# A change to a kernel

A Trainium2 kernel in raw Bass. Each change is traced through the code before it is run; then its result is given, and at the end why.

## The inputs

The reference program's inputs, by name, type and shape:

~~~text
x: float32 [2, 256, 128]
ctx_1024: float32 [2, 512, 128]
g_xattn: float32 [1]
g_ffn: float32 [1]
L0_xattn_Wq1: float32 [128, 512]
L0_xattn_Wk1: float32 [128, 512]
L0_xattn_Wv1: float32 [128, 512]
L0_xattn_Wk2: float32 [128, 512]
L0_xattn_Wv2: float32 [128, 512]
L0_xattn_Wo: float32 [512, 128]
L0_xattn_bo: float32 [128]
L0_ffn_gate_w: float32 [128, 8]
L0_ffn_gate_b: float32 [8]
L0_ffn_w1: float32 [8, 128, 512]
L0_ffn_b1: float32 [8, 512]
L0_ffn_w2: float32 [8, 512, 128]
L0_ffn_b2: float32 [8, 128]
L0_ffn_ws1: float32 [128, 512]
L0_ffn_bs1: float32 [512]
L0_ffn_ws2: float32 [512, 128]
L0_ffn_bs2: float32 [128]
~~~

## The kernel

This version passes the check below. Parts that the changes do not touch are left out, as marked.

~~~python
from contextlib import ExitStack
from math import log
import concourse.bass as bass
from concourse import mybir
F32 = mybir.dt.float32
F16 = mybir.dt.float16
ALU = mybir.AluOpType
ACT = mybir.ActivationFunctionType
AX_X = mybir.AxisListType.X
P = 128
B = 2
T1 = 256
T2 = 512
D = 128
HEADS = 8
DH = 64
INNER = HEADS * DH
PAIRS = HEADS // 2
KEYS = T1 + T2
KT = KEYS // P
QT = T1 // P
NT = B * QT
NH = B * HEADS
E = 8
NE = E + 1
HID = 512
HC = HID // P
NW = 6
WK2, WK1, WQ, WV2, WV1, WO = range(NW)
RING = 7
EORDER = [E] + list(range(E))
EPS = 1e-5
S_ACTV = 64.0
S_W = 1024.0
S_SCORE = S_ACTV * S_ACTV
SHIFT_ROW = S_SCORE
P_SCALE = S_ACTV
SHIFT_P = log(P_SCALE) * DH ** 0.5
NONE = -3.0e38
PICKED = 3.0e38
KT2 = 2
UPP = KT // KT2
NPAIR = B * PAIRS
NU = NPAIR * UPP
RINGP = 7
RINGE = 3
CHUNK0 = -(UPP + 1)
DOUBLE0 = 13
FFN0 = NU
NF = B * NE
STEPS = FFN0 + NF + 4
BIAS_STEP = 13
EARLY = 3
FSPLIT0 = FFN0 - EARLY
TAIL_O0, TAIL_O1, TAIL_WO, TAIL_X, TAIL_GATE, TAIL_COMB, TAIL_B2 = TAIL_STAGES = range(7)
TAIL_STEP = [dict(zip(TAIL_STAGES, (16, 17, 19, 22, 23, 25, 26))),
             dict(zip(TAIL_STAGES, (27, 27, 28, 30, 31, 33, 34)))]
def tail_of(s):
    return [(b, t) for b in range(B) for t in TAIL_STAGES if TAIL_STEP[b][t] == s]
def chunk_of(s):
    p, c = divmod(s - CHUNK0, UPP)
    return (p, c) if 0 <= p < NPAIR else None
def chunk_last(s):
    return chunk_of(s)[1] == 0 and s > CHUNK0
def shift_of(s):
    p, r = divmod(s + 1, UPP)
    return p if r == 0 and 0 <= p < NPAIR else None
def values_of(s):
    if s >= NU + 1:
        return NH - 2 + s - (NU + 1) if s <= NU + 2 else None
    p, r = divmod(s - (UPP + 2), UPP)
    return 2 * p + r if p >= 0 and r < 2 and p < NPAIR - 1 else None
PRE = [(("tc", 0), 0), (("tx", 0), 2), (("k", 0, 0), 4), (("q", 0), 6)]
LATE = {
    -4: [(("k", 0, 1), 2)],
    -3: [(("q", 1), 7)],
    -1: [(("v", 0, 0), 6)],
    0: [(("k", 0, 2), 4), (("q", 2), 7)],
    1: [(("v", 0, 1), 6), (("v", 0, 2), 7)],
    2: [(("v", 0, 3), 4), (("v", 0, 4), 5)],
    3: [(("v", 0, 5), 6), (("k", 0, 3), 4)],
    4: [(("q", 3), 7), (("tc", 1), 4)],
    5: [(("k", 1, 0), 4)],
    6: [(("k", 1, 1), 4)],
    7: [(("v", 1, 0), 7), (("v", 1, 1), 4)],
    8: [(("k", 1, 2), 4)],
    9: [(("v", 1, 2), 7), (("v", 1, 3), 4)],
    10: [(("k", 1, 3), 4)],
    11: [(("v", 1, 4), 7), (("v", 1, 5), 4)],
}
PLACED = PRE + [it for s in sorted(LATE) for it in LATE[s]]
ITEMS = [it for it, _ in PLACED]
BANK = [bank for _, bank in PLACED]
NI = len(ITEMS)
WARM_START, WARM_LAYERNORM = 14, 9
def late_items(s):
    n = len(PRE) + sum(len(LATE[r]) for r in LATE if r < s)
    return list(range(n, n + len(LATE.get(s, []))))
def banks_of(n):
    return {BANK[n], BANK[n] + 1} if ITEMS[n][0] == "k" else {BANK[n]}
def before(n, banks):
    return max([m + 1 for m in range(n) if banks_of(m) & set(banks)], default=0)
def items_ready(*items):
    return max(ITEMS.index(it) for it in items) + 1
SPLIT_BEFORE = {1: [WK2, WK1], 2: [WQ]}
SPLIT_ORDER = [WK2, WK1, WQ, WV2, WV1, WO]
BY_POOL = [WV2, WV1, WO]
SPLIT_AT = {w: sum(1 for v in SPLIT_ORDER[:SPLIT_ORDER.index(w) + 1] if v not in BY_POOL) for w in SPLIT_ORDER}
def score_buf(u):
    return 0 if u < DOUBLE0 else (u - DOUBLE0 + 1) % 2
def score_before(u):
    return max([v + 1 for v in range(u) if score_buf(v) == score_buf(u)], default=0)
LO_LAST = NU - 1
HB = 3
SHARED_LO = range(NF - 1, NF)
def shared(k):
    return sum(1 for m in SHARED_LO if m < k)
def hi_count(k):
    return k + shared(k)
def hid_parts(k):
    return [(0, HC // 2), (HC // 2, HC)] if k in SHARED_LO else [(0, HC)]
def plan_misc():
    uses = []
# ... lines 124 to 129 left out
MISC = plan_misc()
def block_kernel(nc, x, ctx_in, g_xattn, g_ffn, Wq1, Wk1, Wv1, Wk2, Wv2, Wo, bo,
                 gate_w, gate_b, w1, b1, w2, b2, ws1, bs1, ws2, bs2, out):
    stack = ExitStack()
    with stack:
        def sb(name, shape, dt):
            return stack.enter_context(nc.sbuf_tensor(name, shape, dt))
        def sem(name):
            return stack.enter_context(nc.semaphore(name))
        x_sb = sb("x_sb", [P, NT, D], F32)
        prob = sb("prob", [P, RINGE, 2 * KT2 * T1], F32)
        xT = sb("xT", [P, 2, B * T1], F16)
        cT = sb("cT", [P, 2, B * T2], F16)
# ... lines 143 to 158 left out
        ones_row = sb("ones_row", [P, P], F16)
        shift = sb("shift", [P, 2, T1], F16)
# ... lines 161 to 203 left out
        banks = stack.enter_context(nc.psum_tensor("banks", [P, 8, 512], F32))
        def span(first, n):
            return banks[:, first:first + 2, :].rearrange("p a n -> p (a n)")[:, 0:n]
        def units(u):
            first = 2 + 2 * score_buf(u)
            return banks[:, first:first + 2, :]
        o_ps = banks[:, 6, 0:QT * (DH + 1)].rearrange("p (q d) -> p q d", q=QT)
        misc = banks[:, 7, :]
        def tail_bank(b, s):
            return banks[:, 6, :] if (b, s) == (1, TAIL_O1) else misc
# ... lines 214 to 219 left out
        consts = sem("consts")
# ... lines 221 to 228 left out
        item_ps = sem("item_ps")
        item_hi, item_lo = sem("item_hi"), sem("item_lo")
# ... lines 231 to 234 left out
        shift_done = sem("shift_done")
# ... lines 236 to 261 left out
        def ring_a(w):
            n = SPLIT_ORDER.index(w)
            return ring[:, n // 2, n % 2, :]
        def ring_f(j):
            return ring[:, (3 + j) % RING]
        def wait_split(engine, w):
            if w in BY_POOL:
                engine.wait_ge(wp_lo, BY_POOL.index(w) + 1)
            else:
                engine.wait_ge(w_lo, SPLIT_AT[w])
        def ctx_cols(b, t):
            return slice(b * T2 + t * P, b * T2 + (t + 1) * P)
        def item_out(n):
            kind = ITEMS[n][0]
            return span(BANK[n], KEYS) if kind == "k" else banks[:, BANK[n], :]
# ... lines 277 to 279 left out
            def load_a(w):
                dst = ring_a(w)
                if w == WO:
                    sp.dma_start(dst.rearrange("p (c n) -> p c n", n=D),
                                 Wo.rearrange("(c p) n -> p c n", p=P)).then_inc(ld_w[w], 16)
                else:
                    sp.dma_start(dst, w_d[w]).then_inc(ld_w[w], 16)
# ... lines 287 to 324 left out
        def _(pool):
            n = 0
            def link(ins):
                nonlocal n
                n += 1
                ins.then_inc(pool_chain, 1)
                pool.wait_ge(pool_chain, n)
            nc.gpsimd.memset(c_mhalf[:, :], -0.5).then_inc(consts, 1)
            link(nc.gpsimd.memset(ident[:, :], 0.0))
            nc.gpsimd.affine_select(out=ident[:, :], in_=ident[:, :], compare_op=ALU.not_equal, fill=1.0,
                                    base=0, pattern=[[-1, P]], channel_multiplier=1).then_inc(consts, 1)
            pool.wait_ge(consts, 2)
            link(nc.gpsimd.memset(pick_q[:, :, :], 0.0))
            for half in range(2):
                link(nc.gpsimd.affine_select(out=pick_q[:, :, :], in_=pick_q[:, :, :], compare_op=ALU.not_equal,
                                             fill=1.0 / SHIFT_ROW, base=-DH * half, pattern=[[-1, QT], [0, P]],
                                             channel_multiplier=1))
            nc.gpsimd.memset(nmax[:, :, :], 0.0).then_inc(consts, 1)
            nc.gpsimd.memset(ones_row[:, :], SHIFT_ROW).then_inc(consts, 1)
            pool.wait_ge(var_ready, 1)
            nc.gpsimd.tensor_tensor(rstd[:, 0:NT], vare[:, 0:NT], c_mhalf[:, 0:NT], ALU.pow).then_inc(rstd_ready, 1)
            pool.wait_ge(rstd_ready, 1)
            nc.gpsimd.memset(v_hi[:, :, :, DH:DH + 1], S_ACTV).then_inc(consts, 1)
            link(nc.gpsimd.memset(c_sw[:, :], S_W))
            link(nc.gpsimd.memset(c_e[:, :], 2.718281828459045))
            nc.gpsimd.memset(logit[:, :, :], NONE).then_inc(consts, 1)
            nc.gpsimd.memset(pick8[:, :, :], NONE).then_inc(consts, 1)
            nc.gpsimd.memset(comb[:, :, :], 1.0).then_inc(consts, 1)
            def early_hi(j):
                pool.wait_ge(ld_f[j], 32)
                nc.gpsimd.tensor_tensor(wf[:, 0, EORDER[j], :, :].rearrange("p a n -> p (a n)"),
                                        ring_f(j).rearrange("p a n -> p (a n)"),
                                        c_sw[:, :].broadcast_to([P, 2 * 512]), ALU.mult).then_inc(e_hi, 1)
            def early_scaled(j):
                src = ring_f(j).rearrange("p a n -> p (a n)")
                pool.wait_ge(e_hi, j + 1)
                nc.gpsimd.tensor_tensor(src, src, c_sw[:, :].broadcast_to([P, 2 * 512]), ALU.mult).then_inc(e_scaled, 1)
            def early_lo(j):
                pool.wait_ge(e_scaled, j + 1)
                nc.gpsimd.tensor_tensor(wf[:, 1, EORDER[j], :, :].rearrange("p a n -> p (a n)"),
                                        ring_f(j).rearrange("p a n -> p (a n)"),
                                        wf[:, 0, EORDER[j], :, :].rearrange("p a n -> p (a n)"),
                                        ALU.subtract).then_inc(e_lo, 1)
            def lo_by_pool(w):
                n = BY_POOL.index(w)
                pool.wait_ge(wp_hi, n + 1)
                pool.wait_ge(wp_scaled, n + 1)
                nc.gpsimd.tensor_tensor(wa[:, 1, w, :], ring_a(w), wa[:, 0, w, :], ALU.subtract).then_inc(wp_lo, 1)
            def add_bias():
                pool.wait_ge(tanh_done, 1)
                pool.wait_ge(ld_bo, 16)
                link(nc.gpsimd.tensor_scalar(bo_sb[:, :], bo_sb[:, :], gates[:, 2:3], None, ALU.mult))
                pool.wait_ge(xn_ready, NT)
                for t in range(NT):
                    nc.gpsimd.tensor_tensor(x_sb[:, t, :], x_sb[:, t, :], bo_sb[:, :], ALU.add).then_inc(xb_done, 1)
# ... lines 380 to 385 left out
            def prob_lo(u):
                pool.wait_ge(ph_act, u + 1)
                nc.gpsimd.tensor_tensor(p_lo[:, u % RINGP, :, :].rearrange("p a n -> p (a n)"), prob[:, u % RINGE, :],
                                        p_hi[:, u % RINGP, :, :].rearrange("p a n -> p (a n)"),
                                        ALU.subtract).then_inc(pl_done, 1)
# ... lines 391 to 437 left out
        def _(act):
            def split_a(w):
                act.wait_ge(ld_w[w], 16)
                nc.scalar.activation(wa[:, 0, w, :], ring_a(w), ACT.Copy, scale=S_W).then_inc(w_hi, 1)
            def tanh_gates():
# ... lines 443 to 447 left out
                nc.scalar.activation(scales[:, 1:2], gates[:, 3:4], ACT.Copy, scale=1.0 / S_W).then_inc(scales_done, 1)
            def scaled_for_pool(w):
                act.wait_ge(ld_w[w], 16)
                nc.scalar.activation(wa[:, 0, w, :], ring_a(w), ACT.Copy, scale=S_W).then_inc(wp_hi, 1)
                act.wait_ge(wp_hi, BY_POOL.index(w) + 1)
                nc.scalar.activation(ring_a(w), ring_a(w), ACT.Copy, scale=S_W).then_inc(wp_scaled, 1)
            def item_of(n):
                item = ITEMS[n]
                for w in SPLIT_BEFORE.get(n, []):
                    split_a(w)
                act.wait_ge(item_ps, n + 1)
                src = item_out(n)
                kind = item[0]
                if kind == "tx":
                    dst, s = xT[:, 0, :], S_ACTV
                elif kind == "tc":
                    dst, s = cT[:, 0, item[1] * T2:(item[1] + 1) * T2], S_ACTV
                elif kind == "k":
                    _, b, p = item
                    dst, s = k_nat[:, 0, b, p, :], 1.0 / S_W
                elif kind == "q":
                    dst, s = q_nat[:, 0, :, item[1], :], 1.0 / S_W
                    src = src.rearrange("p (b n) -> p b n", b=B)
                else:
                    _, b, t = item
                    dst, s = v_hi[:, b * KT + t, :, 0:DH], 1.0 / S_W
                    src = src.rearrange("p (h d) -> p h d", d=DH)
                nc.scalar.activation(dst, src, ACT.Copy, scale=s).then_inc(item_hi, 1)
            for n in range(len(PRE)):
                if n == 2:
                    tanh_gates()
                item_of(n)
            scaled_for_pool(WV2)
            def exp_unit(u):
                act.wait_ge(score_ps, u + 1)
                if u >= RINGE:
                    act.wait_ge(pl_done, u - RINGE + 1)
                nc.scalar.activation(prob[:, u % RINGE, :], units(u).rearrange("p a n -> p (a n)"), ACT.Exp,
                                     scale=DH ** -0.5 / S_SCORE).then_inc(exp_done, 1)
            def make_hi(u):
                act.wait_ge(exp_done, u + 1)
                if u >= RINGP:
                    act.wait_ge(pv_ps, 2 * QT * ((u - RINGP) // UPP + 1))
                nc.scalar.activation(p_hi[:, u % RINGP, :, :].rearrange("p a n -> p (a n)"), prob[:, u % RINGE, :],
                                     ACT.Copy).then_inc(ph_act, 1)
            def normal_rows(b):
                act.wait_ge(rstd_ready, 2 + b)
                for t in range(QT * b, QT * b + QT):
                    nc.scalar.activation(xn[:, t, :], acc[:, t, :], ACT.Identity, bias=away[:, 1, t:t + 1],
                                         scale=rstd[:, NT + t:NT + t + 1]).then_inc(xn_ready, 1)
            def combine(b):
                act.wait_ge(gate_sum, b + 1)
                tiles = slice(QT * b, QT * b + QT)
                for t in range(QT * b, QT * b + QT):
                    nc.scalar.activation(comb[:, t, 0:E], first[:, t, :], ACT.Identity,
                                         scale=gtop[:, t, 0:1]).then_inc(comb_part, 1)
                act.wait_ge(comb_part, QT * (b + 1))
                nc.scalar.activation(comb_s[:, tiles, :], comb[:, tiles, :], ACT.Identity,
                                     scale=scales[:, 1:2]).then_inc(comb_ready, 1)
            for i in range(CHUNK0, STEPS):
                items = late_items(i)
                if i == -2:
                    scaled_for_pool(WV1)
                if i == -1:
                    scaled_for_pool(WO)
                for b in range(B):
                    if i == TAIL_STEP[b][TAIL_X]:
                        normal_rows(b)
                    if i == TAIL_STEP[b][TAIL_COMB]:
                        combine(b)
                for b, s in tail_of(i - 1):
                    if s in (TAIL_O0, TAIL_O1):
                        act.wait_ge(misc_ps, MISC[(s, b)] + 1)
                        t = QT * b + s
                        nc.scalar.activation(oT[:, 0, t, :], tail_bank(b, s), ACT.Copy,
                                             scale=S_ACTV).then_inc(misc_hi, 1)
                    if s == TAIL_X:
                        act.wait_ge(misc_ps, MISC[(s, b)] + 1)
                        nc.scalar.activation(x2h[:, 0, b * T1:(b + 1) * T1], misc[:, 0:T1], ACT.Copy,
                                             scale=S_ACTV).then_inc(misc_hi, 1)
                if 0 <= i < NU:
                    exp_unit(i)
                for n in items[0:1]:
                    item_of(n)
                if 0 <= i < NU:
                    make_hi(i)
                for n in items[1:]:
                    item_of(n)
                k = i - FFN0
                if 0 <= k < NF:
                    e = EORDER[k % NE]
                    if k < 2:
                        act.wait_ge(pl_done, NU - 2 + k)
                    else:
                        act.wait_ge(hl_done, k - 1)
                        if shared(k - 1) > 0:
                            act.wait_ge(hd_done, shared(k - 1))
                    for c in range(HC):
                        act.wait_ge(h_ps, HC // 2 * k + c // 2 + 1)
                        nc.scalar.activation(hid[:, k % 2, c * T1:(c + 1) * T1],
                                             span(2 * (k % 2), HC * T1)[:, c * T1:(c + 1) * T1], ACT.Gelu,
                                             bias=b1T[:, e * HC + c:e * HC + c + 1],
                                             scale=1.0 / (S_ACTV * S_W)).then_inc(gelu_done, 1)
                j = i - FSPLIT0
                if EARLY <= j < NE:
# ... lines 553 to 555 left out
        def _(dve):
            n_chain = 0
            n_mhi = 0
            def mark(ins):
                nonlocal n_chain
                n_chain += 1
                ins.then_inc(dve_chain, 1)
            def settle():
                dve.wait_ge(dve_chain, n_chain)
            def link(ins):
                mark(ins)
                settle()
            def row_statistics(src, first, tiles):
                for t in range(tiles):
                    mark(nc.vector.bn_stats(stats[:, first + t, :], src[:, t, :]))
                settle()
                for t in range(tiles):
                    last = nc.vector.bn_aggr(mv[:, first + t, :], stats[:, first + t, :])
                    if first > 0 and t == tiles - 1:
                        last.then_inc(var_ready, 1)
                    else:
                        mark(last)
                settle()
                if first > 0:
                    return
                nc.vector.tensor_scalar(vare[:, first:first + tiles], mv[:, first:first + tiles, 1], EPS, None,
                                        ALU.add).then_inc(var_ready, 1)
            def normalise_rows(src, first, tiles, phase):
                dve.wait_ge(rstd_ready, phase)
                for t in range(tiles):
                    nc.vector.tensor_scalar(xn[:, (first + t) % NT, :], src[:, t, :], mv[:, first + t, 0:1],
                                            rstd[:, first + t:first + t + 1], ALU.subtract,
                                            ALU.mult).then_inc(xn_ready, 1)
            def split_a(w):
                dve.wait_ge(w_hi, SPLIT_AT[w])
                nc.vector.scalar_tensor_tensor(out=wa[:, 1, w, :], in0=ring_a(w), scalar=S_W, in1=wa[:, 0, w, :],
                                               op0=ALU.mult, op1=ALU.subtract).then_inc(w_lo, 1)
            def item_of(n):
                item = ITEMS[n]
                if item[0] == "tx":
                    normalise_rows(x_sb, 0, NT, 1)
                for w in SPLIT_BEFORE.get(n, []):
                    split_a(w)
                dve.wait_ge(item_hi, n + 1)
                src = item_out(n)
                kind = item[0]
                if kind == "tx":
                    dst, hi, s = xT[:, 1, :], xT[:, 0, :], S_ACTV
                elif kind == "tc":
                    cols = slice(item[1] * T2, (item[1] + 1) * T2)
                    dst, hi, s = cT[:, 1, cols], cT[:, 0, cols], S_ACTV
                elif kind == "k":
                    _, b, p = item
                    dst, hi, s = k_nat[:, 1, b, p, :], k_nat[:, 0, b, p, :], 1.0 / S_W
                elif kind == "q":
                    dst, hi, s = q_nat[:, 1, :, item[1], :], q_nat[:, 0, :, item[1], :], 1.0 / S_W
                    src = src.rearrange("p (b n) -> p b n", b=B)
                else:
                    t = item[1] * KT + item[2]
                    dst, hi, s = v_lo[:, t, :, :], v_hi[:, t, :, 0:DH], 1.0 / S_W
                    src = src.rearrange("p (h d) -> p h d", d=DH)
                nc.vector.scalar_tensor_tensor(out=dst, in0=src, scalar=s, in1=hi, op0=ALU.mult,
                                               op1=ALU.subtract).then_inc(item_lo, 1)
# ... lines 619 to 621 left out
            for n in range(len(PRE)):
                item_of(n)
            def part_max(p, c):
                dve.wait_ge(max_ps, UPP * p + c + 1)
                if c < QT:
                    src, dst = banks[:, 0:2, :], part[:, p % 2, 0, :, c]
                else:
                    src, dst = banks[:, 0:2, :].rearrange("p h (q n) -> p h q n", q=QT), part[:, p % 2, 1, :, :]
                nc.vector.tensor_reduce(dst, src, AX_X, ALU.max).then_inc(part_done, 1)
            def whole_max(p):
                if p == 0:
                    dve.wait_ge(consts, 4)
                dve.wait_ge(part_done, UPP * (p + 1))
                nc.vector.tensor_reduce(nmax[:, p % 2, :].rearrange("p (h n) -> p h n", h=2)[:, :, 0:QT],
                                        part[:, p % 2, :, :, :].rearrange("p a h q -> p h q a"), AX_X, ALU.max,
                                        negate=True).then_inc(nmax_done, 1)
            def shift_out(p):
                dve.wait_ge(shift_ps, p + 1)
                if p >= 2:
                    dve.wait_ge(score_ps, UPP * (p - 1))
                nc.vector.scalar_tensor_tensor(
                    out=shift[:, p % 2, :].rearrange("p (q n) -> p q n", q=QT),
                    in0=banks[:, 0, 0:P].unsqueeze(1).broadcast_to([P, QT, P]), scalar=SHIFT_P * SHIFT_ROW,
                    in1=pick_q[:, :, :], op0=ALU.add, op1=ALU.mult).then_inc(shift_done, 1)
            def reciprocals(j):
                dve.wait_ge(pv_ps, QT * (j + 1))
                mark(nc.vector.reciprocal(rsum[:, j, :], o_ps[:, :, DH]))
            def normalise(j):
                b, h = divmod(j, HEADS)
                settle()
                nc.vector.tensor_tensor(o_sb[:, QT * b:QT * b + QT, h * DH:(h + 1) * DH], o_ps[:, :, 0:DH],
                                        rsum[:, j, :].unsqueeze(2).broadcast_to([P, QT, DH]),
                                        ALU.mult).then_inc(o_done, 1)
            def lo_of_misc(dst, hi, n, src=misc):
                nc.vector.scalar_tensor_tensor(out=dst, in0=src[:, 0:n], scalar=S_ACTV, in1=hi, op0=ALU.mult,
                                               op1=ALU.subtract).then_inc(misc_done, 1)
            def tail_first(b, s):
                tiles = slice(QT * b, QT * b + QT)
                if s == TAIL_COMB:
                    dve.wait_ge(gate_done, b + 1)
                    link(nc.vector.tensor_reduce(gsum[:, tiles], first[:, tiles, :], AX_X, ALU.add))
                    nc.vector.reciprocal(gtop[:, tiles, 0], gsum[:, tiles]).then_inc(gate_sum, 1)
            def tail(b, s):
                nonlocal n_mhi
                tiles = slice(QT * b, QT * b + QT)
                cols = slice(b * T1, (b + 1) * T1)
                dve.wait_ge(misc_ps, MISC[(s, b)] + 1)
                if s in (TAIL_O0, TAIL_O1, TAIL_X):
                    n_mhi += 1
                    dve.wait_ge(misc_hi, n_mhi)
                if s in (TAIL_O0, TAIL_O1):
                    t = QT * b + s
                    lo_of_misc(oT[:, 1, t, :], oT[:, 0, t, :], INNER, tail_bank(b, s))
                elif s == TAIL_WO:
                    dve.wait_ge(xb_done, NT)
                    dve.wait_ge(scales_done, 2)
                    nc.vector.scalar_tensor_tensor(
                        out=acc[:, tiles, :].rearrange("p t d -> p (t d)"), in0=misc[:, 0:QT * D],
                        scalar=scales[:, 0:1], in1=x_sb[:, tiles, :].rearrange("p t d -> p (t d)"),
                        op0=ALU.mult, op1=ALU.add).then_inc(misc_done, 1)
                    dve.wait_ge(misc_done, MISC[(s, b)] + 1)
                    row_statistics(acc[:, tiles, :], NT + QT * b, QT)
                elif s == TAIL_X:
                    link(nc.vector.tensor_copy(x2T[:, cols], misc[:, 0:T1]))
                    lo_of_misc(x2h[:, 1, cols], x2h[:, 0, cols], T1)
                elif s == TAIL_GATE:
                    nc.vector.tensor_tensor(logit[:, tiles, 0:E], misc[:, 0:QT * E].rearrange("p (t e) -> p t e", e=E),
                                            gb[:, :].unsqueeze(1).broadcast_to([P, QT, E]),
                                            ALU.add).then_inc(misc_done, 1)
                    dve.wait_ge(misc_done, MISC[(s, b)] + 1)
                    for t in range(QT * b, QT * b + QT):
                        mark(nc.vector.max(top8[:, t, :], logit[:, t, 0:E]))
                    settle()
                    link(nc.vector.tensor_reduce(pick8[:, tiles, 0:2], top8[:, tiles, 0:2].unsqueeze(3), AX_X, ALU.max))
                    for t in range(QT * b, QT * b + QT):
                        last = nc.vector.match_replace(marked[:, t, :], pick8[:, t, :], logit[:, t, :], PICKED)
                        if t < QT * b + QT - 1:
                            mark(last)
                    last.then_inc(pick_done, 1)
                elif s == TAIL_COMB:
                    nc.vector.tensor_copy(combT[:, cols], misc[0:NE, 0:T1]).then_inc(misc_done, 1)
                elif s == TAIL_B2:
                    nc.vector.scalar_tensor_tensor(
                        out=acc[:, tiles, :].rearrange("p t d -> p (t d)"), in0=misc[:, 0:QT * D],
                        scalar=gates[:, 3:4], in1=acc[:, tiles, :].rearrange("p t d -> p (t d)"),
                        op0=ALU.mult, op1=ALU.add).then_inc(misc_done, 1)
                    dve.wait_ge(misc_done, MISC[(s, b)] + 1)
            def last_lo(u):
                dve.wait_ge(ph_act, u + 1)
                nc.vector.tensor_tensor(p_lo[:, u % RINGP, :, :].rearrange("p a n -> p (a n)"), prob[:, u % RINGE, :],
                                        p_hi[:, u % RINGP, :, :].rearrange("p a n -> p (a n)"),
                                        ALU.subtract).then_inc(pd_done, 1)
            for i in range(CHUNK0, STEPS):
                if i - 1 == LO_LAST:
                    last_lo(LO_LAST)
                k = i - FFN0 - 1
                if 0 <= k < NF:
                    if k >= HB:
                        dve.wait_ge(y_ps, k - HB + 1)
                    for c0, c1 in hid_parts(k):
                        dve.wait_ge(gelu_done, HC * k + c1)
                        cols = slice(c0 * T1, c1 * T1)
                        nc.vector.tensor_copy(hid_hi[:, k % HB, cols], hid[:, k % 2, cols]).then_inc(hh_done, 1)
                    if k in SHARED_LO:
                        dve.wait_ge(hh_done, hi_count(k + 1))
                        nc.vector.tensor_tensor(hid_lo[:, k % HB, cols], hid[:, k % 2, cols],
                                                hid_hi[:, k % HB, cols], ALU.subtract).then_inc(hd_done, 1)
                if shift_of(i) is not None:
                    shift_out(shift_of(i))
                if chunk_of(i) is not None and not chunk_last(i):
                    p, c = chunk_of(i)
                    part_max(p, c)
                    if c == UPP - 1:
                        whole_max(p)
                for b, s in tail_of(i - 1):
                    tail(b, s)
                for b, s in tail_of(i):
                    tail_first(b, s)
                if values_of(i) is not None:
                    reciprocals(values_of(i))
                    normalise(values_of(i))
                for n in late_items(i):
                    item_of(n)
                if chunk_of(i) is not None and chunk_last(i):
                    part_max(*chunk_of(i))
                k = i - FFN0 - 3
                if 0 <= k < NF:
                    b, e = k // NE, EORDER[k % NE]
                    dve.wait_ge(y_ps, k + 1)
                    if k % NE == 0:
                        dve.wait_ge(comb_ready, b + 1)
                    for t in range(QT):
                        if k >= 1:
                            dve.wait_ge(y_done, QT * (k - 1) + t + 1)
                        nc.vector.scalar_tensor_tensor(
                            out=acc[:, QT * b + t, :], in0=banks[:, 4 + k % 2, t * D:(t + 1) * D],
                            scalar=comb_s[:, QT * b + t, e:e + 1], in1=acc[:, QT * b + t, :],
                            op0=ALU.mult, op1=ALU.add).then_inc(y_done, 1)
                j = i - FSPLIT0 - 1
                if EARLY <= j < NE:
                    dve.wait_ge(f_hi, j - EARLY + 1)
                    e = EORDER[j]
                    nc.vector.scalar_tensor_tensor(
# ... lines 765 to 768 left out
                if i == BIAS_STEP:
                    dve.wait_ge(misc_ps, MISC[("b1", 0)] + 1)
                    nc.vector.tensor_copy(b1T[:, :], misc[:, 0:NE * HC]).then_inc(misc_done, 1)
        @block.tensor
        def _(pe):
            def three(dst, w, a, start=True, stop=True):
                nc.tensor.matmul(dst, w[0], a[0], start=start, stop=False)
                nc.tensor.matmul(dst, w[0], a[1], start=False, stop=False)
                return nc.tensor.matmul(dst, w[1], a[0], start=False, stop=stop)
            def w_pair(w, cols):
                return wa[:, 0, w, cols], wa[:, 1, w, cols]
            def x_pair(cols):
                return xT[:, 0, cols], xT[:, 1, cols]
            def c_pair(cols):
                return cT[:, 0, cols], cT[:, 1, cols]
            def keep_warm(n, bank):
                for _ in range(n):
                    nc.tensor.matmul(banks[:, bank, 0:256], zeros[:, 0:P], zeros[:, :],
                                     start=True, stop=True)
            pe.wait_ge(zeros_ready, 1)
            keep_warm(WARM_START, 6)
            pe.wait_ge(consts, 2)
            def read_out(n):
                if n > 0:
                    pe.wait_ge(item_lo, n)
            def item_of(n):
                item = ITEMS[n]
                kind = item[0]
                dst = item_out(n)
                read_out(before(n, banks_of(n)))
                if kind == "tx":
                    keep_warm(WARM_LAYERNORM, 6)
                    for t in range(NT):
                        pe.wait_ge(xn_ready, t + 1)
                        last = nc.tensor.transpose(dst[:, t * P:(t + 1) * P], xn[:, t, :], ident[:, :])
                elif kind == "tc":
                    b = item[1]
                    pe.wait_ge(ld_ctx[b], 16)
                    for t in range(T2 // P):
                        last = nc.tensor.transpose(dst[:, t * P:(t + 1) * P], ctx_sb[b][:, t, :],
                                                   ident[:, :])
                elif kind == "k":
                    _, b, p = item
                    pair = slice(p * P, (p + 1) * P)
                    wait_split(pe, WK2)
                    pe.wait_ge(item_lo, ITEMS.index(("tc", b)) + 1)
                    three(dst[:, 0:T2], w_pair(WK2, pair), c_pair(slice(b * T2, (b + 1) * T2)))
                    wait_split(pe, WK1)
                    pe.wait_ge(item_lo, ITEMS.index(("tx", 0)) + 1)
                    last = three(dst[:, T2:KEYS], w_pair(WK1, pair), x_pair(slice(b * T1, (b + 1) * T1)))
                elif kind == "q":
                    p = item[1]
                    wait_split(pe, WQ)
                    last = three(dst, w_pair(WQ, slice(p * P, (p + 1) * P)), x_pair(slice(0, B * T1)))
                else:
                    _, b, t = item
                    if t < T2 // P:
                        wait_split(pe, WV2)
                        pe.wait_ge(item_lo, ITEMS.index(("tc", b)) + 1)
                        last = three(dst, c_pair(ctx_cols(b, t)), w_pair(WV2, slice(0, INNER)))
                    else:
                        wait_split(pe, WV1)
                        at = b * T1 + (t - T2 // P) * P
                        last = three(dst, x_pair(slice(at, at + P)), w_pair(WV1, slice(0, INNER)))
                last.then_inc(item_ps, 1)
            for n in range(len(PRE)):
                item_of(n)
            def q_of(p, half, hl, cols):
                b, pp = divmod(p, PAIRS)
                return q_nat[DH * half:DH * half + DH, hl, b, pp, cols]
            def k_of(p, half, hl, cols):
                b, pp = divmod(p, PAIRS)
                return k_nat[DH * half:DH * half + DH, hl, b, pp, cols]
            def max_chunk(p, c):
                b, pp = divmod(p, PAIRS)
                if c == 0:
                    pe.wait_ge(item_hi, items_ready(("k", b, pp), ("q", pp)))
                    if p == 0:
                        read_out(before(NI, [0, 1]))
                    else:
                        pe.wait_ge(shift_done, p)
                else:
                    pe.wait_ge(part_done, UPP * p + c)
                if c < QT:
                    for half in range(2):
                        last = nc.tensor.matmul(banks[:, half, :], q_of(p, half, 0, slice(c * P, c * P + P)),
                                                k_of(p, half, 0, slice(0, T2)), start=True, stop=True)
                else:
                    for q in range(QT):
                        for half in range(2):
                            last = nc.tensor.matmul(banks[:, half, q * T1:(q + 1) * T1],
                                                    q_of(p, half, 0, slice(q * P, q * P + P)),
                                                    k_of(p, half, 0, slice(T2, KEYS)), start=True, stop=True)
                last.then_inc(max_ps, 1)
            def shift_row(p):
                pe.wait_ge(nmax_done, p + 1)
                nc.tensor.transpose(banks[:, 0, 0:P], nmax[:, p % 2, :], ident[:, :]).then_inc(shift_ps, 1)
            def scores(u):
                p, third = divmod(u, UPP)
                b, pp = divmod(p, PAIRS)
                if score_before(u) > 0:
                    pe.wait_ge(exp_done, score_before(u))
                else:
                    read_out(before(NI, [2 + 2 * score_buf(u), 3 + 2 * score_buf(u)]))
                if third == 0:
                    pe.wait_ge(item_lo, items_ready(("k", b, pp), ("q", pp)))
                dst = units(u)
                every = slice(0, T1)
                for n in range(KT2):
                    t = KT2 * third + n
                    keys = slice(t * P, (t + 1) * P)
                    cols = slice(n * T1, (n + 1) * T1)
                    for half in range(2):
                        nc.tensor.matmul(dst[:, half, cols], k_of(p, half, 0, keys), q_of(p, half, 0, every),
                                         start=True, stop=False)
                    for half in range(2):
                        nc.tensor.matmul(dst[:, half, cols], k_of(p, half, 1, keys), q_of(p, half, 0, every),
                                         start=False, stop=False)
                    for half in range(2):
                        nc.tensor.matmul(dst[:, half, cols], k_of(p, half, 0, keys), q_of(p, half, 1, every),
                                         start=False, stop=False)
                    if u == 0 and n == 0:
                        pe.wait_ge(consts, 5)
                    if third == 0 and n == 0:
                        pe.wait_ge(shift_done, p + 1)
                    for half in range(2):
                        rows = slice(DH * half, DH * half + DH)
                        last = nc.tensor.matmul(dst[:, half, cols], ones_row[rows, :], shift[rows, p % 2, :],
                                                start=False, stop=True)
                last.then_inc(score_ps, 1)
            def bank7_free(use):
                if MISC[use] == 0:
                    read_out(before(NI, [7]))
                else:
                    pe.wait_ge(misc_done, MISC[use])
            def values(j):
                p, half = divmod(j, 2)
                b, h = divmod(j, HEADS)
                if j == 0:
                    read_out(before(NI, [6]))
                else:
                    pe.wait_ge(o_done, j)
                if h == 0:
                    pe.wait_ge(item_lo, items_ready(*[("v", b, t) for t in range(KT)]))
                for q in range(QT):
                    for t in range(KT):
                        u = UPP * p + t // KT2
                        if half == 0 and q == 0 and t % KT2 == 0:
                            if u == LO_LAST:
                                pe.wait_ge(pd_done, 1)
                            else:
                                pe.wait_ge(pl_done, u + 1)
                        cols = slice(t % KT2 * T1 + q * P, t % KT2 * T1 + q * P + P)
                        vh, vl = v_hi[:, b * KT + t, h, :], v_lo[:, b * KT + t, h, :]
                        ph, pl = p_hi[:, u % RINGP, half, cols], p_lo[:, u % RINGP, half, cols]
                        nc.tensor.matmul(o_ps[:, q, :], ph, vh, start=(t == 0), stop=False, skip_group_check=True)
                        nc.tensor.matmul(o_ps[:, q, 0:DH], ph, vl, start=False, stop=False, skip_group_check=True)
                        last = nc.tensor.matmul(o_ps[:, q, :], pl, vh, start=False, stop=(t == KT - 1),
                                                skip_group_check=True)
                    last.then_inc(pv_ps, 1)
            def tail(b, s):
                if (b, s) != (1, TAIL_O1):
                    bank7_free((s, b))
                if s in (TAIL_O0, TAIL_O1):
                    pe.wait_ge(o_done, HEADS * (b + 1))
                    for c in range(INNER // P):
                        last = nc.tensor.transpose(tail_bank(b, s)[:, c * P:(c + 1) * P],
                                                   o_sb[:, QT * b + s, c * P:(c + 1) * P], ident[:, :])
                elif s == TAIL_WO:
                    wait_split(pe, WO)
                    for q in range(QT):
                        t = QT * b + q
                        for c in range(INNER // P):
                            cols = slice(c * P, (c + 1) * P)
                            last = three(misc[:, q * D:(q + 1) * D], (oT[:, 0, t, cols], oT[:, 1, t, cols]),
                                         w_pair(WO, cols), start=(c == 0), stop=(c == INNER // P - 1))
                elif s == TAIL_X:
                    pe.wait_ge(xn_ready, NT + QT * (b + 1))
                    for q in range(QT):
                        last = nc.tensor.transpose(misc[:, q * P:(q + 1) * P], xn[:, QT * b + q, :], ident[:, :])
                elif s == TAIL_GATE:
                    pe.wait_ge(ld_rows, 96)
                    for q in range(QT):
                        at = b * T1 + q * P
                        last = nc.tensor.matmul(misc[:, q * E:(q + 1) * E], x2T[:, at:at + P], gw[:, :],
                                                start=True, stop=True)
                elif s == TAIL_COMB:
                    pe.wait_ge(comb_ready, b + 1)
                    for q in range(QT):
                        last = nc.tensor.transpose(misc[0:NE, q * P:(q + 1) * P], comb[:, QT * b + q, :],
                                                   ident[:, :])
                else:
                    for q in range(QT):
                        at = b * T1 + q * P
                        last = nc.tensor.matmul(misc[:, q * D:(q + 1) * D], combT[:, at:at + P], b2_rows[:, :],
                                                start=True, stop=True)
                last.then_inc(misc_ps, 1)
            for i in range(CHUNK0, STEPS):
                if 0 <= i < NU:
                    scores(i)
                if shift_of(i) is not None:
                    shift_row(shift_of(i))
                if chunk_of(i) is not None and not chunk_last(i):
                    max_chunk(*chunk_of(i))
                k = i - FFN0
                if 0 <= k < NF:
                    b, e = k // NE, EORDER[k % NE]
                    if k == 0:
                        pe.wait_ge(shift_done, NPAIR)
                    if k == 1:
                        pe.wait_ge(exp_done, NU)
                    if k >= 2:
                        pe.wait_ge(gelu_done, HC * (k - 1))
                    if k < EARLY:
                        pe.wait_ge(e_lo, k + 1)
                    elif k < NE:
                        pe.wait_ge(f_lo, k - EARLY + 1)
                    if k % NE == 0:
                        pe.wait_ge(misc_done, MISC[(TAIL_X, b)] + 1)
                    tok = slice(b * T1, (b + 1) * T1)
                    for c in range(HC):
                        cols = slice(c * P, (c + 1) * P)
                        last = three(span(2 * (k % 2), HC * T1)[:, c * T1:(c + 1) * T1],
                                     (wf[:, 0, e, 0, cols], wf[:, 1, e, 0, cols]),
                                     (x2h[:, 0, tok], x2h[:, 1, tok]))
                        if c % 2 == 1:
                            last.then_inc(h_ps, 1)
                if values_of(i) is not None:
                    values(values_of(i))
                for n in late_items(i):
                    item_of(n)
                if chunk_of(i) is not None and chunk_last(i):
                    max_chunk(*chunk_of(i))
                k = i - FFN0 - 2
                if 0 <= k < NF:
                    e = EORDER[k % NE]
                    pe.wait_ge(hl_done, k + 1)
                    if k >= 2:
                        pe.wait_ge(y_done, QT * (k - 1))
                    for q in range(QT):
                        for c in range(HC):
                            if q == 0 and c == HC // 2 and k in SHARED_LO:
                                pe.wait_ge(hd_done, shared(k) + 1)
                            at = c * T1 + q * P
                            cols = slice(c * P, (c + 1) * P)
                            last = three(banks[:, 4 + k % 2, q * D:(q + 1) * D],
                                         (hid_hi[:, k % HB, at:at + P], hid_lo[:, k % HB, at:at + P]),
                                         (wf[:, 0, e, 1, cols], wf[:, 1, e, 1, cols]),
                                         start=(c == 0), stop=(c == HC - 1))
                    last.then_inc(y_ps, 1)
                if i == BIAS_STEP:
                    pe.wait_ge(ld_rows, 96)
                    bank7_free(("b1", 0))
                    nc.tensor.transpose(misc[:, 0:NE * HC], b1_rows[:, :],
                                        ident[0:NE * HC, 0:NE * HC]).then_inc(misc_ps, 1)
                for b, s in tail_of(i):
                    tail(b, s)
_INS = ['x', 'ctx_1024', 'g_xattn', 'g_ffn', 'L0_xattn_Wq1', 'L0_xattn_Wk1', 'L0_xattn_Wv1', 'L0_xattn_Wk2',
        'L0_xattn_Wv2', 'L0_xattn_Wo', 'L0_xattn_bo', 'L0_ffn_gate_w', 'L0_ffn_gate_b', 'L0_ffn_w1', 'L0_ffn_b1',
        'L0_ffn_w2', 'L0_ffn_b2', 'L0_ffn_ws1', 'L0_ffn_bs1', 'L0_ffn_ws2', 'L0_ffn_bs2']
_OUTS = [((B, T1, D), 'float32')]
def kernel(**inputs):
# ... lines 1031 to 1033 left out
    from concourse.bass_utils import run_bass_kernel_spmd as _run
    nc = _bacc.Bacc("TRN2", target_bir_lowering=False, num_devices=1)
    arrays, args = {}, []
    for name in _INS:
        a = _np.ascontiguousarray(inputs[name])
        arrays[f"in_{name}_dram"] = a
        args.append(nc.dram_tensor(f"in_{name}_dram", a.shape, _mybir.dt.from_np(a.dtype), kind="ExternalInput").ap())
    for i, (shape, dtype) in enumerate(_OUTS):
        dt = _mybir.dt.from_np(_np.dtype(dtype))
        args.append(nc.dram_tensor(f"out_{i}_dram", shape, dt, kind="ExternalOutput").ap())
# ... lines 1044 to 1048 left out
~~~

## The check

Each version is built for the chip and then run in the instruction-level simulator with its race detector on. The run must end, and the outputs must be finite and agree with the reference within bounds. A version can fail by a data race, a semaphore race, a deadlock, NaN or inf, wrong values, a read of memory that it has not written, or a refusal by the build. The simulator fills memory that was never written with NaN and refuses most reads of bytes that still belong to an earlier tile.

## Change 1, to the kernel above

~~~diff
--- before.py
+++ after.py
@@ -44,8 +44,8 @@
 NU = NPAIR * UPP
 RINGP = 7
 RINGE = 3
-CHUNK0 = -(UPP + 1)
-DOUBLE0 = 13
+CHUNK0 = -UPP
+DOUBLE0 = 15
 FFN0 = NU
 NF = B * NE
 STEPS = FFN0 + NF + 4
@@ -60,8 +60,6 @@
 def chunk_of(s):
     p, c = divmod(s - CHUNK0, UPP)
     return (p, c) if 0 <= p < NPAIR else None
-def chunk_last(s):
-    return chunk_of(s)[1] == 0 and s > CHUNK0
 def shift_of(s):
     p, r = divmod(s + 1, UPP)
     return p if r == 0 and 0 <= p < NPAIR else None
@@ -72,30 +70,35 @@
     return 2 * p + r if p >= 0 and r < 2 and p < NPAIR - 1 else None
 PRE = [(("tc", 0), 0), (("tx", 0), 2), (("k", 0, 0), 4), (("q", 0), 6)]
 LATE = {
-    -4: [(("k", 0, 1), 2)],
-    -3: [(("q", 1), 7)],
+    -3: [(("k", 0, 1), 4)],
+    -2: [(("q", 1), 7)],
     -1: [(("v", 0, 0), 6)],
-    0: [(("k", 0, 2), 4), (("q", 2), 7)],
-    1: [(("v", 0, 1), 6), (("v", 0, 2), 7)],
-    2: [(("v", 0, 3), 4), (("v", 0, 4), 5)],
-    3: [(("v", 0, 5), 6), (("k", 0, 3), 4)],
-    4: [(("q", 3), 7), (("tc", 1), 4)],
-    5: [(("k", 1, 0), 4)],
-    6: [(("k", 1, 1), 4)],
+    0: [(("v", 0, 1), 6), (("v", 0, 2), 7)],
+    1: [(("k", 0, 2), 4)],
+    2: [(("q", 2), 7), (("v", 0, 3), 6)],
+    3: [(("v", 0, 4), 6), (("v", 0, 5), 7)],
+    4: [(("k", 0, 3), 4)],
+    5: [(("q", 3), 7), (("tc", 1), 4)],
+    6: [(("k", 1, 0), 4)],
     7: [(("v", 1, 0), 7), (("v", 1, 1), 4)],
-    8: [(("k", 1, 2), 4)],
+    8: [(("k", 1, 1), 4)],
     9: [(("v", 1, 2), 7), (("v", 1, 3), 4)],
-    10: [(("k", 1, 3), 4)],
+    10: [(("k", 1, 2), 4)],
     11: [(("v", 1, 4), 7), (("v", 1, 5), 4)],
+    12: [(("k", 1, 3), 4)],
 }
 PLACED = PRE + [it for s in sorted(LATE) for it in LATE[s]]
 ITEMS = [it for it, _ in PLACED]
 BANK = [bank for _, bank in PLACED]
 NI = len(ITEMS)
-WARM_START, WARM_LAYERNORM = 14, 9
+WARM_START, WARM_LAYERNORM, WARM_STEP = 14, 9, 8
 def late_items(s):
     n = len(PRE) + sum(len(LATE[r]) for r in LATE if r < s)
     return list(range(n, n + len(LATE.get(s, []))))
+def items_at(s):
+    if s >= 0:
+        return late_items(s)
+    return [n for r in range(CHUNK0, 0) for n in late_items(r)] if s == -1 else []
 def banks_of(n):
     return {BANK[n], BANK[n] + 1} if ITEMS[n][0] == "k" else {BANK[n]}
 def before(n, banks):
@@ -505,11 +508,6 @@
                 nc.scalar.activation(comb_s[:, tiles, :], comb[:, tiles, :], ACT.Identity,
                                      scale=scales[:, 1:2]).then_inc(comb_ready, 1)
             for i in range(CHUNK0, STEPS):
-                items = late_items(i)
-                if i == -2:
-                    scaled_for_pool(WV1)
-                if i == -1:
-                    scaled_for_pool(WO)
                 for b in range(B):
                     if i == TAIL_STEP[b][TAIL_X]:
                         normal_rows(b)
@@ -527,11 +525,11 @@
                                              scale=S_ACTV).then_inc(misc_hi, 1)
                 if 0 <= i < NU:
                     exp_unit(i)
-                for n in items[0:1]:
-                    item_of(n)
-                if 0 <= i < NU:
                     make_hi(i)
-                for n in items[1:]:
+                if i == -1:
+                    scaled_for_pool(WV1)
+                    scaled_for_pool(WO)
+                for n in late_items(i):
                     item_of(n)
                 k = i - FFN0
                 if 0 <= k < NF:
@@ -726,13 +724,13 @@
                         dve.wait_ge(hh_done, hi_count(k + 1))
                         nc.vector.tensor_tensor(hid_lo[:, k % HB, cols], hid[:, k % 2, cols],
                                                 hid_hi[:, k % HB, cols], ALU.subtract).then_inc(hd_done, 1)
-                if shift_of(i) is not None:
-                    shift_out(shift_of(i))
-                if chunk_of(i) is not None and not chunk_last(i):
+                if chunk_of(i) is not None:
                     p, c = chunk_of(i)
                     part_max(p, c)
                     if c == UPP - 1:
                         whole_max(p)
+                if shift_of(i) is not None:
+                    shift_out(shift_of(i))
                 for b, s in tail_of(i - 1):
                     tail(b, s)
                 for b, s in tail_of(i):
@@ -740,10 +738,8 @@
                 if values_of(i) is not None:
                     reciprocals(values_of(i))
                     normalise(values_of(i))
-                for n in late_items(i):
+                for n in items_at(i):
                     item_of(n)
-                if chunk_of(i) is not None and chunk_last(i):
-                    part_max(*chunk_of(i))
                 k = i - FFN0 - 3
                 if 0 <= k < NF:
                     b, e = k // NE, EORDER[k % NE]
@@ -874,27 +870,25 @@
                     pe.wait_ge(item_lo, items_ready(("k", b, pp), ("q", pp)))
                 dst = units(u)
                 every = slice(0, T1)
-                for n in range(KT2):
-                    t = KT2 * third + n
-                    keys = slice(t * P, (t + 1) * P)
-                    cols = slice(n * T1, (n + 1) * T1)
-                    for half in range(2):
-                        nc.tensor.matmul(dst[:, half, cols], k_of(p, half, 0, keys), q_of(p, half, 0, every),
-                                         start=True, stop=False)
-                    for half in range(2):
-                        nc.tensor.matmul(dst[:, half, cols], k_of(p, half, 1, keys), q_of(p, half, 0, every),
-                                         start=False, stop=False)
-                    for half in range(2):
-                        nc.tensor.matmul(dst[:, half, cols], k_of(p, half, 0, keys), q_of(p, half, 1, every),
-                                         start=False, stop=False)
-                    if u == 0 and n == 0:
-                        pe.wait_ge(consts, 5)
-                    if third == 0 and n == 0:
-                        pe.wait_ge(shift_done, p + 1)
-                    for half in range(2):
-                        rows = slice(DH * half, DH * half + DH)
-                        last = nc.tensor.matmul(dst[:, half, cols], ones_row[rows, :], shift[rows, p % 2, :],
-                                                start=False, stop=True)
+                tiles = [(n, half, slice(n * T1, (n + 1) * T1), slice((KT2 * third + n) * P, (KT2 * third + n + 1) * P))
+                         for n in range(KT2) for half in range(2)]
+                for n, half, cols, keys in tiles:
+                    nc.tensor.matmul(dst[:, half, cols], k_of(p, half, 0, keys), q_of(p, half, 0, every),
+                                     start=(n == 0), stop=False)
+                for n, half, cols, keys in tiles:
+                    nc.tensor.matmul(dst[:, half, cols], k_of(p, half, 1, keys), q_of(p, half, 0, every),
+                                     start=False, stop=False)
+                for n, half, cols, keys in tiles:
+                    nc.tensor.matmul(dst[:, half, cols], k_of(p, half, 0, keys), q_of(p, half, 1, every),
+                                     start=False, stop=False)
+                if u == 0:
+                    pe.wait_ge(consts, 5)
+                if third == 0:
+                    pe.wait_ge(shift_done, p + 1)
+                for n, half, cols, keys in tiles:
+                    rows = slice(DH * half, DH * half + DH)
+                    last = nc.tensor.matmul(dst[:, half, cols], ones_row[rows, :], shift[rows, p % 2, :],
+                                            start=False, stop=(n == KT2 - 1))
                 last.then_inc(score_ps, 1)
             def bank7_free(use):
                 if MISC[use] == 0:
@@ -964,11 +958,11 @@
                                                 start=True, stop=True)
                 last.then_inc(misc_ps, 1)
             for i in range(CHUNK0, STEPS):
+                if i % UPP == UPP - 1 and chunk_of(i) is not None:
+                    max_chunk(*chunk_of(i))
                 if 0 <= i < NU:
                     scores(i)
-                if shift_of(i) is not None:
-                    shift_row(shift_of(i))
-                if chunk_of(i) is not None and not chunk_last(i):
+                if i % UPP != UPP - 1 and chunk_of(i) is not None:
                     max_chunk(*chunk_of(i))
                 k = i - FFN0
                 if 0 <= k < NF:
@@ -995,10 +989,15 @@
                             last.then_inc(h_ps, 1)
                 if values_of(i) is not None:
                     values(values_of(i))
-                for n in late_items(i):
-                    item_of(n)
-                if chunk_of(i) is not None and chunk_last(i):
-                    max_chunk(*chunk_of(i))
+                if i < 0:
+                    for n in late_items(i):
+                        item_of(n)
+                    keep_warm(WARM_STEP, 5)
+                if shift_of(i) is not None:
+                    shift_row(shift_of(i))
+                if i >= 0:
+                    for n in late_items(i):
+                        item_of(n)
                 k = i - FFN0 - 2
                 if 0 <= k < NF:
                     e = EORDER[k % NE]
~~~

### Trace

1. The diff, hunk by hunk.
 - `CHUNK0` goes from -4 to -3 (`UPP` = 6//2 = 3). `DOUBLE0` goes from 13 to 15, which moves the point where scores alternate between banks 2,3 and 4,5. `chunk_last` goes.
 - `LATE` is re-timed. `("k",0,1)` moves to banks 4,5 at step -3, `("q",1)` to bank 7 at -2, `("v",0,0)` stays in bank 6 at -1, and later items shift. `WARM_STEP` = 8 and `items_at` are new.
 - ScalarE: `scaled_for_pool(WV1)` and `(WO)` both run at -1. `make_hi` follows `exp_unit` directly, then all items.
 - VectorE: part maxima come before `shift_out`. Items of steps -3 to -1 are all read at -1 through `items_at`.
 - TensorE `scores`: the loops are regrouped, `start=(n == 0)`, `stop` only at n = 1, banks 2..5.
 - TensorE step loop: `max_chunk` is moved around `scores`, and `shift_row` comes after the items for negative steps and before them otherwise. `keep_warm(WARM_STEP, 5)` is added at each step below 0, in bank 5.

2. Step numbers. `chunk_of(-3)` = (0,0), `chunk_of(-1)` = (0,2), `chunk_of(2)` = (1,2), and the last is `chunk_of(20)` = (7,2). `shift_of(-1)` = 0, `shift_of(2)` = 1, `shift_of(20)` = 7. `whole_max(p)` therefore falls in the same step as `shift_out(p)`, so part maxima must come first on VectorE, and in the new code they do.

3. Does step -1 deadlock? TensorE runs `max_chunk(0,2)` (waits `part_done` >= 2), item 6, `keep_warm`, then `shift_row(0)` (waits `nmax_done` >= 1). VectorE runs `part_max(0,2)`, `whole_max(0)`, `shift_out(0)`, then items 4, 5, 6. Item 6 on TensorE waits `read_out(before(6,{6}))`; the last earlier user of bank 6 is item 3, so `item_lo` >= 4, reached in `PRE`. Item 4 waits `before(4,{4,5})` = 3, also in `PRE`. Item 5 in bank 7 has no earlier user. Item 6 also waits `wp_lo` >= 1, which the Pool engine derives from WV2, scaled by ScalarE before the loop. No wait points at the deferred `item_lo` 5 to 7, so there is no cycle here.

4. A middle step, i = 2. TensorE: `max_chunk(1,2)` waits `part_done` >= 5, met by chunk (1,1) at step 1. Then come `scores(2)`, `shift_row(1)` on `nmax_done` >= 2, and items `("q",2)` and `("v",0,3)`. VectorE reaches `nmax_done` 2 without needing the new items. It closes.

5. Are the items ready for each pair's first chunk? Pair 1 at step 0 needs k01 and q1, placed at -3 and -2. Pair 2 at 3 needs k02 and q2, placed at 1 and 2. Pair 3 at 6 needs k03 and q3, at 4 and 5. Pairs 4 to 7 at 9, 12, 15, 18 need keys placed at 6, 8, 10, 12. `("tc",1)` at 5 precedes `("k",1,0)` at 6. Values of batch 0 end at 3 and `values(0)` runs at 5. Each is earlier than its use.

6. What does the new warm-up write in bank 5 meet? The lines are:
 `nc.tensor.matmul(banks[:, bank, 0:256], zeros[:, 0:P], zeros[:, :], start=True, stop=True)`
 with bank = 5. `keep_warm` contains no wait and no increment. At i = -3 TensorE does:
 `for n in late_items(i): item_of(n)` and then `keep_warm(WARM_STEP, 5)`.
 `late_items(-3)` = [4], item `("k",0,1)`, `BANK[4]` = 4. `item_out(4)` is `span(4, KEYS)`: 768 columns, that is bank 4 columns 0:512 and bank 5 columns 0:256. The second half is written by `last = three(dst[:, T2:KEYS], ...)`, which is exactly bank 5, 0:256. It then does `last.then_inc(item_ps, 1)`, making `item_ps` 5. The eight zero matmuls follow at once on the same engine and target the same 256 columns.

7. Could a reader have finished before those matmuls? ScalarE's item 4 starts only after `act.wait_ge(item_ps, n + 1)` = 5, which is signalled by the last k matmul. It reads all 768 columns into `k_nat[:, 0, 0, 1, :]` and increments `item_hi`. TensorE tests neither `item_hi` nor `item_lo` between `item_ps` 5 and the zero matmuls. The access pair (ScalarE read of bank 5, TensorE write of bank 5) has no order in either direction. The Trainium skill's page on PSUM says that two engines in one bank and quadrant at the same time raise a collision, and that nothing arbitrates it; TensorE against a ScalarE read is among the measured pairs.

8. Is VectorE affected too? With `items_at`, item 4 is read on VectorE only at i = -1, `in0=src` over the same span. TensorE has by then issued the warm-up matmuls of -3 and probably of -2; the wait `part_done` >= 1 in `max_chunk(0,1)` orders none of the item reads. So VectorE would subtract from zeros: the low part becomes about minus the high part for the 256 x-keys of pair 1. Wrong values would also follow, but the unordered access comes earlier.

9. Does an earlier wait save step -3 for item 2, `("k",0,0)`, also in banks 4,5? `read_out(3)` in item 4 waits `item_lo` >= 3, so item 2 is fully read. Only item 4 is hit.

10. `scores` grouping: `start=True` at n = 0 for each half clears the whole bank's bits. At n = 1 the first matmul has `start=False` and finds bits clear in columns 256:512, so it overwrites. Each half has its own bank, and the n = 0 matmul precedes. Later matmuls add. The values are right by the zero-region rule.

11. `DOUBLE0` = 15: `score_buf(15)` = 1, banks 4,5. `read_out(before(NI,[4,5]))` waits the item `("k",1,3)` of step 12, already placed. `score_buf(23)` = 1, the same as before, so the feed-forward bank plan holds there.

12. `scaled_for_pool(WV1)` and `(WO)` at -1: the Pool order is WV2, WV1, WO as in `BY_POOL`, and the first WV1 item is `("v",0,4)` at step 3. The ring reloads are in `load_f`, partly left out; nothing is concluded from them.

13. Weighing. The bank 5 overlap is met at the first loop step on every schedule, since no semaphore separates the eight zero matmuls from the ScalarE and VectorE reads of item 4. No cycle was found before it. The forecast is a data race on PSUM bank 5, with wrong keys for pair 1 as its consequence had it gone on.

Verdict before the run: it fails with a data race (chance of passing: 4 in 100).

### Result

The version failed with a data race.

~~~text
PsumBankConflict: PSUM bank conflict (core 0): Activation READ(banks) and the earlier PE WRITE(banks) both use PSUM bank 5, partitions 0-31, and nothing orders them: the earlier instruction is PE instruction #56 and engine Activation is only synchronized with PE instructions through #48.
Prior Instruction I-1256 :  PE Matmult out=[dt.float32@banks_set+2560:[[4096, 128], [1, 256]]] in=[dt.float16@zeros_set:[[256, 128], [1, 256]], dt.float16@zeros_set:[[256, 128], [1, 128]]] start_tensor_calc=True stop_tensor_calc=True tile_size=(128, 128) tile_position=(0, 0) 
Current Instruction I-317 : ACT Activation wait:S[item_ps]>=5 out=[dt.float16@k_both_set+768:[[12288, 128], [1, 768]]] in=[dt.float32@banks_set+2048:[[4096, 128], [1, 768]], 0, 0.0009765625, 0] func=ActivationFunctionType.Copy  update:S[item_hi]++1
~~~

## Trying a fix

Steps 6 and 7 hold: PE #56 minus #48 is the eight `WARM_STEP` matmuls after `item_ps` 5; offset 2560 is bank 5, inside the Activation read's 2048 plus 768 columns. The warm-up needs a bank without pending readers: before `scores(0)`, bank 3 has none.

~~~diff
--- before.py
+++ after.py
@@ -993,5 +993,5 @@
                     for n in late_items(i):
                         item_of(n)
-                    keep_warm(WARM_STEP, 5)
+                    keep_warm(WARM_STEP, 3)
                 if shift_of(i) is not None:
                     shift_row(shift_of(i))
~~~

`("tx", 0)` fills only bank 2, maxima use banks 0 and 1, and no item uses bank 3. `scores(0)` follows the warm-up on TensorE and starts bank 3 afresh; its reader waits for `score_ps`. No wait is added, so no cycle arises. The remaining risk is a hidden fault: the regrouped scores share one start and stop per bank, and ring reloads are partly left out. Neither looks likely to fail. Chance of passing: 87 in 100.

The patched version passed the check.

The run confirms that the race is gone, and the check found no second fault behind it; the patched version was not run on a chip. The patch cures the fault: the eight matmuls still run at each negative step, now in a bank that no other engine reads before `scores(0)`. It adds no wait and gives up neither an overlap nor a part of the change. The guess about the left-out ring reloads was borne out in simulation only.

## Why change 1 failed

The deciding rule is in the message: one bank, two engines, and "nothing orders them". The PSUM page of the Trainium skill gives the bank and quadrant collision. An increment attached to the item's last matmul orders only what came before it on TensorE, not the fillers behind it.

Before the change these lines were safe: `keep_warm` ran only in bank 6, before `("q", 0)` was placed there, and nothing wrote zeros between an item and its readers.

A chip would be harmed (not run): an overlap gives an error and bad reads. In any case VectorE reads item 4 only after `shift_out(0)`, when zeros already lie in those columns.

The trace in hindsight. The forecast was right, and steps 6 and 7 decided it. The recount holds: `item_ps` 5, `read_out` 3, `part_done` 2 and 5, `score_buf(15)` 1 and `score_buf(23)` 1. Step 8 named a second consequence, wrong low parts for pair 1. It has the same cause, and the patched version does not have it, as its step warm-ups leave bank 5. Step 13 is wrong about VectorE: `shift_out(0)` waits for `shift_ps`, which the transpose behind the warm-ups of all three negative steps increments, so the VectorE read of item 4 is ordered after them. Only the ScalarE read is unordered, and the "probably" of step 8 is too weak. The pass bears out steps 3, 4, 10 and 11 in simulation, since the lines they rest on are unchanged there. Step 12 left the ring reloads open; no line of `load_f` is printed, so its words "partly left out" understate what is missing.

To carry over. When filler matmuls are added after an item has signalled its result, list every bank that the item spans, the second bank of a two-bank span included, and find the wait that orders its readers before the filler, or give the filler a bank that no pending reader uses.
